# A change to a kernel

A Trainium2 kernel in Tile for eight cores. Each change is traced through the code before it is run; then its result is given, and at the end why.

## The reference

~~~python
import numpy as np
import jax
import jax.numpy as jnp
def _softmax(x, axis=-1):
    return jax.nn.softmax(x, axis=axis)
def _gelu(x):
    return jax.nn.gelu(x, approximate=True)
def _silu(x):
    return jax.nn.silu(x)
def _sigmoid(x):
    return jax.nn.sigmoid(x)
def _layernorm(x, axis=-1, eps=1e-05):
    m = jnp.mean(x, axis=axis, keepdims=True)
    v = jnp.var(x, axis=axis, keepdims=True)
    return (x - m) / jnp.sqrt(v + eps)
def _scatter_add(tgt, idx, src, axis=0):
    return tgt.at[idx].add(src)
def _segment_sum(src, seg, n):
    return jax.ops.segment_sum(src, seg, n)
kernel_name = 'mk_flamingo_gated_d1_seqx_r4_00dab9'
def setup_float32(seed: int=0):
    np.random.seed(seed)
    _w = jnp.asarray
    def _rec_inputs():
        import jax
        import jax.numpy as jnp
        _rk = jax.random.key(0)
        x = 7.22e-05 + 1 * jax.random.normal(jax.random.fold_in(_rk, 1), (4, 512, 512), jnp.float32)
        _lenS = 512 - jax.random.randint(jax.random.fold_in(_rk, 7), (4,), 0, max(1, 512 // 4) + 1, jnp.int32)
        _lenS2 = 512 - jax.random.randint(jax.random.fold_in(_rk, 8), (4,), 0, max(1, 512 // 4) + 1, jnp.int32)
        _ctx_512P = jax.random.normal(jax.random.fold_in(_rk, 11), (4, 16, 128), jnp.float32)
        _ctx_512c = jax.random.dirichlet(jax.random.fold_in(_rk, 511), 0.3 * jnp.ones((16,), jnp.float32), (4, 512))
        _ctx_512t = jnp.einsum('bsk,bkd->bsd', _ctx_512c, _ctx_512P)
        _ctx_512t = _ctx_512t * jax.lax.rsqrt(jnp.mean(jnp.square(_ctx_512t)) + 1e-12) * 0.953939
        ctx_512 = -0.000514642 + 1.00011 * (_ctx_512t + 0.3 * jax.random.normal(jax.random.fold_in(_rk, 611), (4, 512, 128), jnp.float32))
        _g = jax.random.normal(jax.random.fold_in(_rk, 9001), (2, 1), jnp.float32)
        _g = jnp.sign(_g) * jnp.maximum(jnp.abs(_g), 1.0) + (_g == 0) * 1.0
        g_xattn = _g[0]
        g_ffn = _g[1]
        return (x, ctx_512, g_xattn, g_ffn)
    x, ctx_512, g_xattn, g_ffn = _rec_inputs()
    def _L0_xattn_setup():
        import jax, jax.numpy as jnp
        import numpy as np
        B, S, H, NH, L = (2, 512, 512, 16, 128)
        HD = H // NH
        key = jax.random.key(0)
        k1, k2, k3, k4, k5 = jax.random.split(key, 5)
        scale = 0.02
        return {'q': jax.random.normal(k1, (B, S, H), dtype=jnp.float32), 'latent_kv': jax.random.normal(k2, (B, S, L), dtype=jnp.float32), 'Wq': jax.random.normal(k3, (H, H), dtype=jnp.float32) * scale, 'Wkv_expand': jax.random.normal(k4, (2 * H, L), dtype=jnp.float32) * scale, 'Wout': jax.random.normal(k5, (H, H), dtype=jnp.float32) * scale}
    _L0_xattn_all = _L0_xattn_setup()
    _L0_xattn_in = {k: v for k, v in _L0_xattn_all.items() if k in ('Wq', 'Wkv_expand', 'Wout')}
    del _L0_xattn_all
    def _L0_ffn_setup():
        import jax, jax.numpy as jnp
        import numpy as np
        BF16 = jnp.bfloat16
        E4M3 = jnp.float8_e4m3fn
        FEATURES = 512
        HIDDEN = 2048
        B, S = (4, 512)
        def _qdot(x, w, out_dtype=BF16):
            return jnp.dot(x.astype(E4M3), w.astype(E4M3), preferred_element_type=out_dtype)
        key = jax.random.key(0)
        k1, k2, k3 = jax.random.split(key, 3)
        x = jax.random.normal(k1, (B, S, FEATURES), dtype=BF16)
        w_gating = jax.random.normal(k2, (2, FEATURES, HIDDEN), dtype=jnp.float32) / np.sqrt(FEATURES)
        w_linear = jax.random.normal(k3, (HIDDEN, FEATURES), dtype=jnp.float32) / np.sqrt(HIDDEN)
        return {'x': x, 'w_gating': w_gating, 'w_linear': w_linear}
    _L0_ffn_all = _L0_ffn_setup()
    _L0_ffn_in = {k: v for k, v in _L0_ffn_all.items() if k in ('w_gating', 'w_linear')}
    del _L0_ffn_all
    return {'x': x, 'ctx_512': ctx_512, 'g_xattn': g_xattn, 'g_ffn': g_ffn, 'L0_xattn_Wq': _L0_xattn_in['Wq'], 'L0_xattn_Wkv_expand': _L0_xattn_in['Wkv_expand'], 'L0_xattn_Wout': _L0_xattn_in['Wout'], 'L0_ffn_w_gating': _L0_ffn_in['w_gating'], 'L0_ffn_w_linear': _L0_ffn_in['w_linear']}
def reference_float32(x, ctx_512, g_xattn, g_ffn, L0_xattn_Wq, L0_xattn_Wkv_expand, L0_xattn_Wout, L0_ffn_w_gating, L0_ffn_w_linear):
    import jax
    import jax.numpy as jnp
    def _L0_xattn_ref(q, latent_kv, Wq, Wkv_expand, Wout):
        import jax, jax.numpy as jnp
        import numpy as np
        B, S, H, NH, L = (2, 512, 512, 16, 128)
        HD = H // NH
        b, sq, _ = q.shape
        sk = latent_kv.shape[1]
        qp = q @ Wq.T
        kv = latent_kv @ Wkv_expand.T
        k, v = jnp.split(kv, 2, axis=-1)
        qh = qp.reshape(b, sq, NH, HD).transpose(0, 2, 1, 3)
        kh = k.reshape(b, sk, NH, HD).transpose(0, 2, 1, 3)
        vh = v.reshape(b, sk, NH, HD).transpose(0, 2, 1, 3)
        inv_sqrt_d = 1.0 / jnp.sqrt(jnp.float32(HD))
        scores = jnp.einsum('bhqd,bhkd->bhqk', qh, kh) * inv_sqrt_d
        causal = jnp.tril(jnp.ones((sq, sk), dtype=bool))
        scores = jnp.where(causal, scores, jnp.finfo(scores.dtype).min)
        attn = jax.nn.softmax(scores, axis=-1)
        out = jnp.einsum('bhqk,bhkd->bhqd', attn, vh)
        out = out.transpose(0, 2, 1, 3).reshape(b, sq, H)
        return out @ Wout.T
    def _L0_ffn_ref(x, w_gating, w_linear):
        import jax, jax.numpy as jnp
        import numpy as np
        BF16 = jnp.bfloat16
        E4M3 = jnp.float8_e4m3fn
        FEATURES = 512
        HIDDEN = 2048
        B, S = (4, 512)
        def _qdot(x, w, out_dtype=BF16):
            return jnp.dot(x.astype(E4M3), w.astype(E4M3), preferred_element_type=out_dtype)
        ff_gate = _qdot(x, w_gating[0])
        gate_value = jax.nn.gelu(ff_gate)
        ff1 = _qdot(x, w_gating[1])
        activations = gate_value * ff1
        outputs = _qdot(activations, w_linear)
        return outputs
    x = x + jnp.tanh(g_xattn[0]) * _L0_xattn_ref(_layernorm(x, axis=-1), ctx_512, L0_xattn_Wq, L0_xattn_Wkv_expand, L0_xattn_Wout)
    x = x + jnp.tanh(g_ffn[0]) * _L0_ffn_ref(_layernorm(x, axis=-1), L0_ffn_w_gating, L0_ffn_w_linear)
    return x
_drawn_inputs = setup_float32
def setup_float32(seed=0):
    import zlib
    import numpy as np
    out = dict(_drawn_inputs(seed))
    spreads = {}
    factors = {'L0_xattn_Wq': 13.393}
    for name, (base, spread) in spreads.items():
        noise = np.random.default_rng([zlib.crc32(name.encode()), seed]).standard_normal(out[name].shape)
        drawn = base * np.exp(spread * noise) if base else spread * noise
        out[name] = jnp.asarray(drawn.astype(out[name].dtype))
    for name, factor in factors.items():
        out[name] = (out[name] * factor).astype(out[name].dtype)
    return out
def setup_inputs():
    return {k: jnp.asarray(v).astype(jnp.bfloat16) for k, v in setup_float32(0).items()}
def reference(**inputs):
    out = reference_float32(**{k: v.astype(jnp.float32) for k, v in inputs.items()})
    return jax.tree.map(lambda v: v.astype(jnp.bfloat16), out)
~~~

## The kernel

This version passes the check below.

~~~python
import numpy as np
import ml_dtypes
import concourse.tile as tile
import concourse.bass as bass
from concourse import mybir
from concourse.masks import make_identity
from concourse.libnrt import ArmIdentity
from concourse.kernels.custom_comms.operand import get_peer_info
ALL = ("core_a", "core_b", "hbm")
BF = mybir.dt.bfloat16
F32 = mybir.dt.float32
U16 = mybir.dt.uint16
I32 = mybir.dt.int32
ALU = mybir.AluOpType
ACT = mybir.ActivationFunctionType
POOL = mybir.EngineType.Pool
GUARD = [mybir.EngineType.PE, mybir.EngineType.Activation, mybir.EngineType.DVE, POOL, mybir.EngineType.SP]
SCALE = float(1.0 / np.sqrt(np.float32(32.0)))
EPS = 1e-5
MIN16 = 1.5 * 2.0 ** -6
def input_shard_spec():
    return {
        "x": (("core_a", "core_b"), None, None),
        "ctx_512": (("core_a", "core_b"), None, None),
        "L0_ffn_w_gating": (None, None, ALL),
        "L0_ffn_w_linear": (ALL, None),
    }
class Quant:
    def __init__(self, nc, tmp, out, in_, shape, tag, eng=None):
        self.nc, self.out, self.in_, self.eng = nc, out, in_, eng or nc.vector
        self.t = tmp.tile([128] + shape, U16, name="qt" + tag)
        self.m = tmp.tile([128] + shape, BF, name="qm" + tag)
        self.k = 0
    def step(self, n=1):
        for _ in range(n):
            if self.k == 0:
                self.nc.vector.tensor_scalar(out=self.t[:], in0=self.in_.bitcast(U16), scalar1=0x7F80, scalar2=0x40,
                                             op0=ALU.bitwise_and, op1=ALU.bitwise_or)
            elif self.k == 1:
                self.nc.vector.tensor_scalar(out=self.m[:], in0=self.t[:].bitcast(BF), scalar1=MIN16, scalar2=16.0,
                                             op0=ALU.max, op1=ALU.mult)
            elif self.k == 2:
                self.eng.tensor_tensor(out=self.t[:].bitcast(BF), in0=self.in_, in1=self.m[:], op=ALU.add)
            elif self.k == 3:
                self.eng.tensor_tensor(out=self.out, in0=self.t[:].bitcast(BF), in1=self.m[:], op=ALU.subtract)
            self.k += 1
        return self
def kernel(tc, ins, outs):
    nc = tc.nc
    x, ctx = ins["x"], ins["ctx_512"]
    wq, wkv, wout = ins["L0_xattn_Wq"], ins["L0_xattn_Wkv_expand"], ins["L0_xattn_Wout"]
    wg, wl = ins["L0_ffn_w_gating"], ins["L0_ffn_w_linear"]
    gx, gf = ins["g_xattn"], ins["g_ffn"]
    out = outs[0]
    groups = [list(range(8))]
    pid = nc.sync.partition_id()
    par = nc.sync.snap(pid % 2)
    tri = (np.arange(128)[:, None] <= (2 * np.arange(64)[None, :] + np.arange(2)[:, None, None]))
    mask_d = nc.inline_tensor(np.concatenate([tri, tri], axis=2).astype(ml_dtypes.bfloat16), name="mask_tri")
    low = np.where(np.arange(256)[None, None, :] <= (2 * np.arange(128)[None, :, None] + np.arange(2)[:, None, None]),
                   3e38, -3e38)
    low_d = nc.inline_tensor(low.astype(ml_dtypes.bfloat16), name="mask_low")
    with (
        tc.sbuf_pool(name="const", bufs=1) as const,
        tc.sbuf_pool(name="work", bufs=2) as work,
        tc.sbuf_pool(name="qtmp", bufs=2) as qtmp,
        tc.sbuf_pool(name="ffn", bufs=4) as ffn,
        tc.sbuf_pool(name="ffn0", bufs=1) as ffn0,
        tc.sbuf_pool(name="qts", bufs=3) as qts,
        tc.sbuf_pool(name="wk1", bufs=1) as wk1,
        tc.sbuf_pool(name="wtmp", bufs=4) as wtmp,
        tc.psum_pool(name="ps_t", bufs=2) as ps_t,
        tc.psum_pool(name="ps_a", bufs=2) as ps_a,
        tc.psum_pool(name="ps_s", bufs=2) as ps_s,
        tc.manual_schedule(engines={mybir.EngineType.PE, mybir.EngineType.Activation, mybir.EngineType.DVE, POOL}),
    ):
        ctx_sb = const.tile([128, 4, 128], BF, name="ctx_sb")
        nc.scalar.dma_start(out=ctx_sb[:], in_=ctx[0].rearrange("(p k) f -> p k f", p=128))
        wq_sb = const.tile([128, 4, 512], BF, name="wq_sb")
        wqv = wq.rearrange("(k p) f -> p k f", p=128)
        nc.scalar.dma_start(out=wq_sb[:, 0:2], in_=wqv[:, 0:2])
        x_sb = const.tile([128, 2, 512], BF, name="x_sb")
        xv = x[0].rearrange("(b p two) d -> p b two d", p=128, two=2)
        wkv_sb = const.tile([128, 8, 128], BF, name="wkv_sb")
        nc.sync.dma_start(out=x_sb[:, 0, :], in_=xv[:, 0, bass.ds(par, 1), :].rearrange("p o d -> p (o d)"))
        nc.sync.dma_start(out=wkv_sb[:], in_=wkv.rearrange("(p k) f -> p k f", p=128))
        nc.sync.dma_start(out=x_sb[:, 1, :], in_=xv[:, 1, bass.ds(par, 1), :].rearrange("p o d -> p (o d)"))
        nc.sync.dma_start(out=wq_sb[:, 2:4], in_=wqv[:, 2:4])
        wg_sb = const.tile([128, 2, 4, 256], BF, name="wg_sb")
        for g in range(2):
            nc.sync.dma_start(out=wg_sb[:, g], in_=wg[g].rearrange("(k p) f -> p k f", p=128))
        mask = const.tile([128, 128], BF, name="mask")
        nc.sync.dma_start(out=mask[:], in_=mask_d[bass.ds(par, 1)].rearrange("o p c -> p (o c)"))
        wout_sb = const.tile([128, 4, 512], BF, name="wout_sb")
        nc.sync.dma_start(out=wout_sb[:], in_=wout.rearrange("(k p) f -> p k f", p=128))
        wl_sb = const.tile([128, 2, 512], BF, name="wl_sb")
        nc.sync.dma_start(out=wl_sb[:], in_=wl.rearrange("(k p) f -> p k f", p=128))
        g_sb = const.tile([128, 2], BF, name="g_sb")
        nc.sync.dma_start(out=g_sb[:, 0:1], in_=gx.rearrange("(o a) -> o a", o=1).to_broadcast((128, 1)))
        nc.sync.dma_start(out=g_sb[:, 1:2], in_=gf.rearrange("(o a) -> o a", o=1).to_broadcast((128, 1)))
        low_sb = const.tile([128, 256], BF, name="low_sb")
        nc.sync.dma_start(out=low_sb[:], in_=low_d[bass.ds(par, 1)].rearrange("o p c -> p (o c)"))
        pid2 = nc.partition_id(engines=[mybir.EngineType.SP, mybir.EngineType.Activation, POOL])
        warm = const.tile([128, 512], BF, name="warm")
        nc.vector.memset(warm[:], 0.0)
        ones = const.tile([128, 1], BF, name="ones")
        nc.gpsimd.memset(ones[:], 1.0)
        neghalf = const.tile([128, 1], F32, name="neghalf")
        nc.gpsimd.memset(neghalf[:], -0.5)
        ident = const.tile([128, 128], BF, name="ident")
        make_identity(nc, ident[:])
        ones2 = const.tile([2, 128], BF, name="ones2")
        nc.gpsimd.memset(ones2[:], 1.0)
        qpad = const.tile([128, 4, 4, 256], BF, name="qpad")
        for g in range(4):
            nc.gpsimd.memset(qpad[:, g].bitcast(F32), 0.0)
        v1 = const.tile([128, 4, 16, 33], BF, name="v1")
        nc.gpsimd.memset(v1[:, :, :, 32:33], 1.0)
        attn = tc.sbuf_pool(name="attn", bufs=1)
        attn_p = attn.__enter__()
        P = [attn_p.tile([128, 16, 256], BF, name="P0"), attn_p.tile([128, 16, 512], BF, name="P1")]
        for b in range(2):
            nc.gpsimd.memset(P[b][:, :, 0:64].bitcast(F32), 0.0)
        warm_e = const.tile([128, 1], F32, name="warm_e")
        nc.scalar.activation(out=warm_e[:], in_=warm[:, 0:1], func=ACT.Exp)
        th = const.tile([128, 2], F32, name="th")
        pw = ps_s.tile([128, 1024], F32, name="s")
        def fill(n):
            for _ in range(n):
                nc.tensor.matmul(pw[:, 0:512], lhsT=warm[:, 0:128], rhs=warm[:], start=True, stop=True)
        def transposes(srcs):
            pt = ps_t.tile([128, 1024], BF, name="pt")
            for i, s in enumerate(srcs):
                nc.tensor.transpose(pt[0:s.shape[1], i * 128:(i + 1) * 128], s, ident[:])
            return pt
        def layernorm_tail(st, name):
            mv = work.tile([128, 2], F32, name=name + "mv")
            ve = work.tile([128, 1], F32, name=name + "ve")
            rstd = work.tile([128, 1], F32, name=name + "rs")
            nc.vector.bn_aggr(out=mv[:], in_=st[:])
            nc.vector.tensor_scalar(out=ve[:], in0=mv[:, 1:2], scalar1=EPS, scalar2=None, op0=ALU.add)
            nc.gpsimd.tensor_tensor(out=rstd[:], in0=ve[:], in1=neghalf[:], op=ALU.pow)
            return mv[:, 0:1], rstd[:]
        def layernorm_stats(src, name):
            st = work.tile([128, 6], F32, name=name + "st")
            nc.vector.bn_stats(out=st[:], in_=src)
            return layernorm_tail(st, name)
        kT = const.tile([128, 4, 512], BF, name="kT")
        wqT = const.tile([128, 4, 512], BF, name="wqT")
        woutT = const.tile([128, 4, 512], BF, name="woutT")
        xnT = const.tile([128, 4, 256], BF, name="xnT")
        ctxT = const.tile([128, 512], BF, name="ctxT")
        wkvT = const.tile([128, 1024], BF, name="wkvT")
        def kproj(g, copy=nc.scalar.copy):
            pk = ps_a.tile([128, 512], F32, name="pa")
            nc.tensor.matmul(pk[:], lhsT=wkvT[:, g * 128:(g + 1) * 128], rhs=ctxT[:], start=True, stop=True)
            copy(out=kT[:, g, :], in_=pk[:])
        def vproj(k, copy):
            pv = ps_a.tile([128, 512], F32, name="pa")
            nc.tensor.matmul(pv[:], lhsT=ctxT[:, k * 128:(k + 1) * 128], rhs=wkvT[:, 512:1024], start=True, stop=True)
            copy(out=v1[:, k, :, 0:32], in_=pv[:].rearrange("p (h d) -> p h d", d=32))
        def wT(dst, src, g, copy):
            pt = transposes([src[:, g, i * 128:(i + 1) * 128] for i in range(4)])
            copy(out=dst[:, :, g * 128:(g + 1) * 128], in_=pt[:, :512].rearrange("p (i o) -> p i o", i=4))
        def wT2_pe(src, i):
            return transposes([src[:, o, (i + j) * 128:(i + j + 1) * 128] for j in range(2) for o in range(4)])
        def wT2_copy(dst, pt, i, copy):
            copy(out=dst[:, i:i + 2, :].rearrange("p i o -> p (i o)"), in_=pt[:])
        def qproj(b, gs):
            n = len(gs)
            pq = ps_a.tile([128, 512], F32, name="pa")
            for j, g in enumerate(gs):
                for i in range(4):
                    nc.tensor.matmul(pq[:, j * 128:(j + 1) * 128], lhsT=wqT[:, i, g * 128:(g + 1) * 128],
                                     rhs=xnT[:, i, b * 128:(b + 1) * 128], start=(i == 0), stop=(i == 3))
            qT = qts.tile([128, 4, 128], BF, name="qT")
            nc.scalar.copy(out=qT[:, :n].rearrange("p g q -> p (g q)"), in_=pq[:, :n * 128])
            return qT
        def qpads(b, gs, qT):
            for h in range(4):
                rows = slice(32 * h, 32 * h + 32)
                nc.vector.tensor_copy(out=qpad[rows, gs[0]:gs[-1] + 1, h, b * 128:(b + 1) * 128],
                                      in_=qT[rows, :len(gs)])
        def mask_mul(dst, n):
            nc.vector.tensor_tensor(out=dst[:, :, 64:192], in0=dst[:, :, 64:192],
                                    in1=mask[:].unsqueeze(1).to_broadcast((128, n, 128)), op=ALU.mult)
        def scores0(g):
            s = ps_s.tile([128, 1024], F32, name="s")
            for h in range(4):
                o = (h // 2) * 512 + (h % 2) * 192
                nc.tensor.matmul(s[:, o:o + 64], lhsT=kT[:, g, 128:256], rhs=qpad[:, g, h, 64:128],
                                 start=True, stop=True)
                nc.tensor.matmul(s[:, o + 64:o + 192], lhsT=kT[:, g, 0:128], rhs=qpad[:, g, h, 0:128],
                                 start=True, stop=True)
            dst = P[0][:, 4 * g:4 * g + 4]
            nc.scalar.activation(
                out=dst[:, :, 64:256].rearrange("p (b h) c -> p b h c", b=2),
                in_=s[:].rearrange("p (b c) -> p b c", b=2)[:, :, :384].rearrange("p b (h c) -> p b h c", h=2),
                func=ACT.Exp, scale=SCALE)
        def mask0(g):
            mask_mul(P[0][:, 4 * g:4 * g + 4], 4)
        def scores1(i):
            g, hp = i // 2, i % 2
            s = ps_s.tile([128, 1024], F32, name="s")
            for j in range(2):
                h, o = 2 * hp + j, 512 * j
                for kb, c, q0, n in ((3, 0, 192, 64), (2, 64, 128, 128), (1, 192, 128, 128), (0, 320, 128, 128)):
                    nc.tensor.matmul(s[:, o + c:o + c + n], lhsT=kT[:, g, kb * 128:(kb + 1) * 128],
                                     rhs=qpad[:, g, h, q0:q0 + n], start=True, stop=True)
            nc.scalar.activation(out=P[1][:, 2 * i:2 * i + 2, 64:512],
                                 in_=s[:].rearrange("p (b c) -> p b c", b=2)[:, :, :448], func=ACT.Exp, scale=SCALE)
        def mask1(i):
            mask_mul(P[1][:, 2 * i:2 * i + 2], 2)
        at2 = const.tile([128, 2, 512], BF, name="at")
        at = [at2[:, b].rearrange("p (h d) -> p h d", h=16) for b in range(2)]
        rec = const.tile([128, 2, 16], F32, name="rec")
        def av(b, half):
            norms((av_mm(b, half),))
        def norms(avs):
            for b, half, pov in avs:
                nc.vector.reciprocal(out=rec[:, b, half * 8:half * 8 + 8].unsqueeze(2), in_=pov[:, :, 32:33])
            for b, half, pov in avs:
                rc = rec[:, b, half * 8:half * 8 + 8]
                nc.vector.tensor_tensor(out=at[b][:, half * 8:half * 8 + 8, :], in0=pov[:, :, 0:32],
                                        in1=rc.unsqueeze(2).to_broadcast((128, 8, 32)), op=ALU.mult)
        def av_mm(b, half):
            n = 2 * b + 2
            po = ps_a.tile([128, 512], F32, name="pa")
            pov = po[:, :264].rearrange("p (h c) -> p h c", c=33)
            for h8 in range(8):
                hh = half * 8 + h8
                for j in range(n):
                    nc.tensor.matmul(pov[:, h8, :], lhsT=P[b][:, hh, j * 128:(j + 1) * 128],
                                     rhs=v1[:, n - 1 - j, hh, :], start=(j == 0), stop=(j == n - 1))
            return b, half, pov
        flag = const.tile([1, 1], I32, name="flag")
        def count_safe():
            ok = work.tile([128, 32], BF, name="ok")
            rv = rec[:].rearrange("p b h -> p (b h)")
            nc.vector.tensor_scalar(out=ok[:], in0=rv, scalar1=1e-15, scalar2=None, op0=ALU.is_ge)
            nc.vector.scalar_tensor_tensor(out=ok[:], in0=rv, scalar=1e15, in1=ok[:], op0=ALU.is_le, op1=ALU.mult)
            return ok
        def sum_safe(ok):
            pc = ps_t.tile([128, 512], F32, name="pt")
            nc.tensor.matmul(pc[0:1, 0:32], lhsT=ones[:], rhs=ok[:], start=True, stop=True)
            return pc
        def set_flag(pc):
            with nc.allow_low_precision("a count of at most 4096"):
                nc.vector.tensor_reduce(out=flag[:], in_=pc[0:1, 0:32], axis=mybir.AxisListType.X, op=ALU.add)
        def safe_attention(i):
            qs, ks = P[0][:, 4, :], P[0][:, 8:10, :].rearrange("p a c -> p (a c)")
            vs = P[0][:, 10, 0:132].rearrange("p (k c) -> p k c", k=4)
            nc.vector.tensor_copy(out=qs, in_=qpad[:].rearrange("p g h q -> p (g h) q")[:, bass.ds(i, 1), :]
                                  .rearrange("p o q -> p (o q)"))
            nc.vector.tensor_copy(out=ks, in_=kT[:, bass.ds(i // 4, 1), :].rearrange("p o k -> p (o k)"))
            nc.vector.tensor_copy(out=vs, in_=v1[:, :, bass.ds(i, 1), :].rearrange("p k o c -> p k (o c)"))
            mx = work.tile([128, 2], F32, name="mx")
            for b in range(2):
                kn = 256 * (b + 1)
                sv = ps_a.tile([128, 512], F32, name="pa")[:, 0:kn]
                nc.tensor.matmul(sv, lhsT=qs[:, b * 128:(b + 1) * 128], rhs=ks[:, 0:kn], start=True, stop=True)
                nc.vector.tensor_tensor(out=sv[:, kn - 256:kn], in0=sv[:, kn - 256:kn], in1=low_sb[:], op=ALU.min)
                nc.vector.tensor_reduce(out=mx[:, b:b + 1], in_=sv, axis=mybir.AxisListType.X, op=ALU.max)
            nm = work.tile([128, 2, 2], BF, name="nm")
            nc.vector.tensor_scalar(out=nm[:, :, 0], in0=mx[:], scalar1=-1.0, scalar2=None, op0=ALU.mult)
            nc.vector.scalar_tensor_tensor(out=nm[:, :, 1], in0=mx[:], scalar=-1.0, in1=nm[:, :, 0],
                                           op0=ALU.mult, op1=ALU.subtract)
            pt = transposes([nm[:, b] for b in range(2)])
            mT = work.tile([2, 256], BF, name="mT")
            nc.vector.tensor_copy(out=mT[:], in_=pt[0:2, 0:256])
            for b in range(2):
                s = ps_a.tile([128, 512], F32, name="pa")
                n, q0 = 2 * b + 2, b * 128
                w = n * 128 - 64
                for k in range(n):
                    lo, hi, q = (0, 64, q0 + 64) if k == 0 else (k * 128 - 64, k * 128 + 64, q0)
                    nc.tensor.matmul(s[:, lo:hi], lhsT=ones2[:], rhs=mT[:, q:q0 + 128], start=True, stop=False)
                    nc.tensor.matmul(s[:, lo:hi], lhsT=ks[:, (n - 1 - k) * 128:(n - k) * 128],
                                     rhs=qs[:, q:q0 + 128], start=False, stop=True)
                dst = P[b][:, 0:1, :]
                nc.scalar.activation(out=dst[:, 0, 64:64 + w], in_=s[:, 0:w], func=ACT.Exp, scale=SCALE)
                nc.vector.tensor_scalar(out=dst[:, :, 64:192], in0=dst[:, :, 64:192], scalar1=3e38, scalar2=None,
                                        op0=ALU.min)
                mask_mul(dst, 1)
                po = ps_a.tile([128, 512], F32, name="pa")
                for j in range(n):
                    nc.tensor.matmul(po[:, 0:33], lhsT=P[b][:, 0, j * 128:(j + 1) * 128], rhs=vs[:, n - 1 - j, :],
                                     start=(j == 0), stop=(j == n - 1))
                rc = work.tile([128, 1], F32, name="rc")
                nc.vector.reciprocal(out=rc[:], in_=po[:, 32:33])
                nc.vector.tensor_scalar(out=at[b][:, bass.ds(i, 1), :].rearrange("p o d -> p (o d)"), in0=po[:, 0:32],
                                        scalar1=rc[:], scalar2=None, op0=ALU.mult)
        def safe_tail(b):
            atf, xb = P[0][:, 4:6, :].rearrange("p a c -> p (a c)"), P[0][:, 6:8, :].rearrange("p a c -> p (a c)")
            nc.vector.tensor_copy(out=atf, in_=at2[:, bass.ds(b, 1), :].rearrange("p o d -> p (o d)"))
            nc.vector.tensor_copy(out=xb, in_=x_sb[:, bass.ds(b, 1), :].rearrange("p o d -> p (o d)"))
            pt = transposes([atf[:, i * 128:(i + 1) * 128] for i in range(4)])
            aT = P[0][:, 8:10, :].rearrange("p a c -> p (a c)")
            nc.vector.tensor_copy(out=aT, in_=pt[:, :512])
            po = ps_a.tile([128, 512], F32, name="pa")
            for i in range(4):
                nc.tensor.matmul(po[:], lhsT=aT[:, i * 128:(i + 1) * 128], rhs=woutT[:, i, :],
                                 start=(i == 0), stop=(i == 3))
            y = wk1.tile([128, 512], F32, name="y")
            nc.vector.scalar_tensor_tensor(out=y[:], in0=po[:], scalar=th[:, 0:1], in1=xb, op0=ALU.mult, op1=ALU.add)
            nc.vector.tensor_copy(out=x1[:, bass.ds(b, 1), :].rearrange("p o d -> p (o d)"), in_=y[:])
            xq = round_rows(y[:], *layernorm_stats(y[:], "l2"))
            pt = transposes([xq[:, i * 128:(i + 1) * 128] for i in range(4)])
            nc.vector.tensor_copy(out=xqT[:, bass.ds(b, 1), :].rearrange("p o d -> p (o d)"), in_=pt[:, :512])
        attnT = const.tile([128, 2, 512], BF, name="attnT")
        x1 = const.tile([128, 2, 512], F32, name="x1")
        xqT = const.tile([128, 2, 512], BF, name="xqT")
        xqs = {}
        HALVES = [slice(0, 256), slice(256, 512)]
        def at_transpose(b):
            for half in range(2):
                pt = transposes([at2[:, b, i * 128:(i + 1) * 128] for i in (2 * half, 2 * half + 1)])
                nc.vector.tensor_copy(out=attnT[:, b, HALVES[half]], in_=pt[:, :256])
        def outproj(b):
            pas = [ps_a.tile([128, 512], F32, name="pa")[:, 0:256] for _ in HALVES]
            for pa, cs in zip(pas, HALVES):
                for i in range(4):
                    nc.tensor.matmul(pa, lhsT=attnT[:, b, i * 128:(i + 1) * 128], rhs=woutT[:, i, cs],
                                     start=(i == 0), stop=(i == 3))
            return pas
        def residual(b, pas):
            for pa, cs in zip(pas, HALVES):
                nc.vector.scalar_tensor_tensor(out=x1[:, b, cs], in0=pa, scalar=th[:, 0:1],
                                               in1=x_sb[:, b, cs], op0=ALU.mult, op1=ALU.add)
            st = work.tile([128, 2, 6], F32, name="l2sth")
            for i, cs in enumerate(HALVES):
                nc.vector.bn_stats(out=st[:, i, :], in_=x1[:, b, cs])
            xqs[b] = layernorm_tail(st, "l2")
        def round_x(b, between=lambda: None):
            xqs[b] = round_rows(x1[:, b, :], *xqs[b], between)
        def round_rows(src, mean, rstd, between=lambda: None):
            xn = wk1.tile([128, 512], F32, name="xn2")
            t = wk1.tile([128, 512], I32, name="x2t")
            m = wk1.tile([128, 512], F32, name="x2m")
            r = wk1.tile([128, 512], F32, name="x2r")
            xq = work.tile([128, 512], BF, name="xq")
            for cs in HALVES:
                nc.vector.tensor_scalar(out=xn[:, cs], in0=src[:, cs], scalar1=mean, scalar2=rstd,
                                        op0=ALU.subtract, op1=ALU.mult)
            for cs in HALVES:
                nc.vector.tensor_scalar(out=t[:, cs], in0=xn[:, cs].bitcast(I32), scalar1=0x7F800000,
                                        scalar2=0x00400000, op0=ALU.bitwise_and, op1=ALU.bitwise_or)
            for cs in HALVES:
                nc.vector.tensor_scalar(out=m[:, cs], in0=t[:, cs].bitcast(F32), scalar1=MIN16, scalar2=2.0 ** 20,
                                        op0=ALU.max, op1=ALU.mult)
            for cs in HALVES:
                nc.vector.tensor_tensor(out=r[:, cs], in0=xn[:, cs], in1=m[:, cs], op=ALU.add)
            between()
            for cs in HALVES:
                nc.vector.tensor_tensor(out=xq[:, cs], in0=r[:, cs], in1=m[:, cs], op=ALU.subtract)
            return xq
        def xq_transpose(b):
            xq = xqs[b]
            pt = transposes([xq[:, i * 128:(i + 1) * 128] for i in range(4)])
            for cs in HALVES:
                nc.vector.tensor_copy(out=xqT[:, b, cs], in_=pt[:, cs])
        wgq = [const.tile([128, 2, 4, 128], BF, name=f"wgq{h}") for h in range(2)]
        wlq = const.tile([128, 1024], BF, name="wlq")
        wgall = const.tile([128, 16, 1024], BF, name="wga")
        wga = [wgall[:, 8 * h:8 * h + 8, :] for h in range(2)]
        wla = const.tile([128, 8, 1024], BF, name="wla")
        def quant_wg(h, g):
            return Quant(nc, wtmp, wgq[h][:, g], wg_sb[:, g, :, h * 128:(h + 1) * 128], [4, 128], "w", nc.gpsimd)
        def quant_wl(i):
            return Quant(nc, wtmp, wlq[:, i * 512:(i + 1) * 512].rearrange("p (k f) -> p k f", k=4),
                         wl_sb[:, i, :].rearrange("p (k f) -> p k f", k=4), [4, 128], "w", nc.gpsimd)
        def xn_transpose(b, xn):
            pt = transposes([xn[:, i * 128:(i + 1) * 128] for i in range(4)])
            nc.vector.tensor_copy(out=xnT[:, :, b * 128:(b + 1) * 128],
                                  in_=pt[:, :512].rearrange("p (i c) -> p i c", i=4))
        def normed(b, st):
            xn = work.tile([128, 512], BF, name="xn")
            nc.vector.tensor_scalar(out=xn[:], in0=x_sb[:, b, :], scalar1=st[0], scalar2=st[1],
                                    op0=ALU.subtract, op1=ALU.mult)
            return xn
        srcs = [wgq[0][:].rearrange("p g k f -> p (g k f)"), wgq[1][:].rearrange("p g k f -> p (g k f)"), wlq[:]]
        dsts = [wga[0], wga[1], wla[:]]
        incs = {}
        def broadcast(i):
            incs[i] = cc.remote_dma_broadcast_einops(dsts[i], srcs[i], remote_sem=cc.sems[i], repeat="R p f -> S p R f")
        aq = [const.tile([128, 16, 128], BF, name=f"aq{b}") for b in range(2)]
        class Gate:
            def __init__(self, b, u, js=(0, 1, 2, 3)):
                self.b, self.h, self.rr, self.js = b, u // 2, u % 2, js
                self.s = ps_s.tile([128, 1024], F32, name="s")
            def mm(self, *js):
                for j in js:
                    w = wga[self.h][:, 4 * self.rr + j, :].rearrange("p (g k f) -> p g k f", g=2, k=4)
                    for g in range(2):
                        o = g * 512 + self.js.index(j) * 128
                        for k in range(4):
                            nc.tensor.matmul(self.s[:, o:o + 128], lhsT=w[:, g, k, :],
                                             rhs=xqT[:, self.b, k * 128:(k + 1) * 128],
                                             start=(k == 0), stop=(k == 3))
                return self
            def gelu(self):
                if self.b == 0:
                    c = 8 * self.h + 4 * self.rr
                    self.ge, self.f1 = [t[:, c:c + 4, :].rearrange("p c q -> p (c q)") for t in (ge0, f10)]
                else:
                    self.ge, self.f1 = [ffn.tile([128, 512], BF, name=n)[:] for n in ("ge", "f1")]
                nc.scalar.activation(out=self.ge, in_=self.s[:, 0:512], func=ACT.Gelu_apprx_tanh)
                nc.scalar.copy(out=self.f1, in_=self.s[:, 512:1024])
                return self
            def quants(self, eng=None):
                c = 8 * self.h + 4 * self.rr
                q = Quant(nc, qtmp, aq[self.b][:, c:c + 4, :].rearrange("p c t -> p (c t)"), self.f1, [512], "a", eng)
                mul = lambda: nc.vector.tensor_tensor(out=self.f1, in0=self.f1, in1=self.ge, op=ALU.mult)
                return [mul] + [q.step] * 4
            def last(self):
                ge = ffn.tile([128, 256], BF, name="geh")
                nc.scalar.activation(out=ge[:], in_=self.s[:, 0:256], func=ACT.Gelu_apprx_tanh)
                a = ffn.tile([128, 256], BF, name="ah")
                nc.vector.tensor_tensor(out=a[:], in0=self.s[:, 512:768], in1=ge[:], op=ALU.mult)
                c = 8 * self.h + 4 * self.rr + self.js[0]
                return Quant(nc, qtmp, aq[self.b][:, c:c + 2, :].rearrange("p c t -> p (c t)"), a[:], [256], "h")
        def together(units, engs=(None, None)):
            for steps in zip(*[u.quants(e) for u, e in zip(units, engs)]):
                for step in steps:
                    step()
        o_sb = [const.tile([128, 512], BF, name=f"o{b}") for b in range(2)]
        class Down:
            def __init__(self, b, c0, n):
                self.b, self.c0, self.n = b, c0, n
                self.py = ps_a.tile([128, 512], F32, name="pa")
            def mm(self, lo, hi):
                for c in range(lo, hi):
                    h, r = c // 8, c % 8
                    nc.tensor.matmul(self.py[:, :self.n], lhsT=aq[self.b][:, c, :],
                                     rhs=wla[:, r, h * 512 + self.c0:h * 512 + self.c0 + self.n],
                                     start=(c == 0), stop=(c == 15))
                return self
            def out(self):
                cs = slice(self.c0, self.c0 + self.n)
                nc.vector.scalar_tensor_tensor(out=o_sb[self.b][:, cs], in0=self.py[:, :self.n], scalar=th[:, 1:2],
                                               in1=x1[:, self.b, cs], op0=ALU.mult, op1=ALU.add)
        ge0 = ffn0.tile([128, 16, 128], BF, name="ge0")
        f10 = ffn0.tile([128, 16, 128], BF, name="f10")
        def safe_gate(c):
            s = ps_a.tile([128, 512], F32, name="pa")
            w = P[1][:, 4:6, :].rearrange("p a c -> p (a c)")
            nc.vector.tensor_copy(out=w, in_=wgall[:, bass.ds(c, 1), :].rearrange("p o c -> p (o c)"))
            for g in range(2):
                for k in range(4):
                    nc.tensor.matmul(s[:, g * 128:g * 128 + 128], lhsT=w[:, g * 512 + k * 128:g * 512 + (k + 1) * 128],
                                     rhs=xqT[:, 0, k * 128:(k + 1) * 128], start=(k == 0), stop=(k == 3))
            for t, o, f in ((ge0, 0, ACT.Gelu_apprx_tanh), (f10, 128, ACT.Copy)):
                nc.scalar.activation(out=t[:, bass.ds(c, 1), :].rearrange("p o q -> p (o q)"), in_=s[:, o:o + 128], func=f)
        with tc.collective(replica_groups=groups, shared_outs=dsts, sems=3) as cc:
            fill(5)
            pt = transposes([ctx_sb[:, k, :] for k in range(4)])
            nc.vector.tensor_copy(out=ctxT[:].rearrange("f (p k) -> f p k", k=4),
                                  in_=pt[:, :512].rearrange("f (k p) -> f p k", k=4))
            wT(wqT, wq_sb, 0, nc.scalar.copy)
            wT(wqT, wq_sb, 1, nc.scalar.copy)
            st0 = layernorm_stats(x_sb[:, 0, :], "l1")
            fill(1)
            pt = transposes([wkv_sb[:, k, :] for k in range(8)])
            wkvTv = wkvT[:].rearrange("f (p k) -> f p k", k=8)
            ptv = pt[:].rearrange("f (k p) -> f p k", k=8)
            nc.scalar.copy(out=wkvTv[:, 0:64, :], in_=ptv[:, 0:64, :])
            fill(1)
            st1 = work.tile([128, 6], F32, name="l1st")
            nc.vector.bn_stats(out=st1[:], in_=x_sb[:, 1, :])
            xn0 = normed(0, st0)
            st1 = layernorm_tail(st1, "l1")
            xn_transpose(0, xn0)
            kproj(0)
            qt01 = qproj(0, (0, 1))
            nc.vector.tensor_copy(out=wkvTv[:, 64:128, :], in_=ptv[:, 64:128, :])
            xn1 = normed(1, st1)
            wT(wqT, wq_sb, 2, nc.scalar.copy)
            kproj(1)
            qpads(0, (0, 1), qt01)
            wT(wqT, wq_sb, 3, nc.vector.tensor_copy)
            scores0(0)
            q00 = quant_wg(0, 0).step(4)
            kproj(2, nc.vector.tensor_copy)
            qt23 = qproj(0, (2, 3))
            qpads(0, (2, 3), qt23)
            scores0(1)
            mask0(0)
            q01 = quant_wg(0, 1).step(4)
            broadcast(0)
            xn_transpose(1, xn1)
            vproj(0, nc.vector.tensor_copy)
            kproj(3)
            scores0(2)
            mask0(1)
            scores0(3)
            ptw0 = wT2_pe(wout_sb, 0)
            nc.scalar.activation(out=th[:], in_=g_sb[:], func=ACT.Tanh)
            vproj(1, nc.scalar.copy)
            qt1 = qproj(1, (0, 1, 2, 3))
            mask0(2)
            mask0(3)
            wT2_copy(woutT, ptw0, 0, nc.vector.tensor_copy)
            q10 = quant_wg(1, 0).step(4)
            ptw1 = wT2_pe(wout_sb, 2)
            wT2_copy(woutT, ptw1, 2, nc.scalar.copy)
            avs = [av_mm(0, 0), av_mm(0, 1)]
            qpads(1, (0, 1, 2, 3), qt1)
            norms(avs)
            scores1(0)
            scores1(1)
            at_transpose(0)
            scores1(2)
            q11 = quant_wg(1, 1).step(4)
            broadcast(1)
            ql0 = quant_wl(0).step(2)
            pas = outproj(0)
            scores1(3)
            residual(0, pas)
            ql0.step(2)
            vproj(2, nc.scalar.copy)
            mask1(0)
            mask1(1)
            mask1(2)
            scores1(4)
            vproj(3, nc.scalar.copy)
            scores1(5)
            round_x(0, lambda: mask1(3))
            scores1(6)
            scores1(7)
            avs = av_mm(1, 0)
            xq_transpose(0)
            for i in (4, 5):
                mask1(i)
            norms([avs])
            for i in (6, 7):
                mask1(i)
            quant_wl(1).step(4)
            broadcast(2)
            for i in range(2):
                cc.wait_inc(cc.sems[i], incs[i], acquire=[dsts[i]])
            us = [Gate(0, 0).mm(0, 1)]
            av(1, 1)
            us[0].mm(2, 3).gelu()
            cc.wait_inc(cc.sems[2], incs[2], acquire=[dsts[2]])
        at_transpose(1)
        ok = count_safe()
        us.append(Gate(0, 1).mm(0))
        pas = outproj(1)
        pc = sum_safe(ok)
        us[1].mm(1, 2, 3).gelu()
        us.append(Gate(0, 2).mm(0, 1, 2, 3).gelu())
        us.append(Gate(0, 3).mm(0, 1, 2))
        residual(1, pas)
        set_flag(pc)
        safe = nc.values_load(flag[:], engines=GUARD, min_val=0, max_val=4096)
        round_x(1)
        xq_transpose(1)
        us[3].mm(3).gelu()
        with tc.If(safe < 4096, preferred_fallthrough_block=False):
            with tc.For_i(0, 16) as i:
                safe_attention(i)
            with tc.For_i(0, 2) as b:
                safe_tail(b)
            with tc.For_i(0, 16) as c:
                safe_gate(c)
        attn.__exit__(None, None, None)
        together(us[0:2])
        together(us[2:4])
        vs = [Gate(1, u).mm(0, 1, 2, 3).gelu() for u in range(3)]
        together(vs[0:2], (None, nc.gpsimd))
        together(vs[2:3])
        Down(0, 0, 512).mm(0, 16).out()
        qa = Gate(1, 3, (0, 1)).mm(0, 1).last().step(3)
        qb = Gate(1, 3, (2, 3)).mm(2, 3).last()
        qa.step()
        qb.step(4)
        da, db = Down(1, 0, 256), Down(1, 256, 256)
        da.mm(0, 14)
        db.mm(0, 4)
        da.mm(14, 16).out()
        db.mm(4, 16).out()
        PIECES = [(0, 0, 512), (1, 0, 256), (1, 256, 256)]
        recv_pool = tc.sbuf_pool(name="recv", bufs=1)
        recv_p = recv_pool.__enter__()
        recv = [recv_p.tile([128, 4, 2, n], BF, name=f"recv{i}") for i, (b, c0, n) in enumerate(PIECES)]
        outv = out.rearrange("b (k p two) d -> p b k two d", p=128, two=2)
        with tc.collective(replica_groups=groups, shared_outs=[r[:] for r in recv], sems=len(PIECES)) as cc:
            for part in ((0,), (1, 2)):
                for arm in tc.SwitchCoreId([POOL], n=128):
                    rank = arm.logical % 8
                    dst = next(a for a in map(lambda k: ArmIdentity(k, n=128), range(128))
                               if a.logical == arm.logical - rank)
                    if rank == 0:
                        if part[0] == 0:
                            cc.wait_entry_barrier(synchronizes=[r[:] for r in recv])
                        total = 0
                        for k in range(128):
                            a = ArmIdentity(k, n=128)
                            if a.logical // 8 == arm.logical // 8 and a.logical != arm.logical:
                                total += get_peer_info(a.pa, arm.pa).peer_dma_mask.bit_count()
                        for i in part:
                            cc.wait_inc(cc.sems[i], total, acquire=[recv[i][:]])
                    else:
                        info = get_peer_info(arm.pa, dst.pa)
                        for i in part:
                            b, c0, n = PIECES[i]
                            cc.remote_dma(recv[i][:, rank // 2, rank % 2, :], o_sb[b][:, c0:c0 + n],
                                          remote_sem=cc.sems[i], pid=dst.pa.pnc, routing_id=dst.pa.rid,
                                          dma_engine_mask=info.peer_dma_mask)
                with tc.If(pid2 == 0):
                    own = nc.gpsimd if part[0] else nc.sync
                    for i in part:
                        b, c0, n = PIECES[i]
                        own.dma_start(out=outv[:, 0, b, 0, c0:c0 + n], in_=o_sb[b][:, c0:c0 + n])
                    for i in part:
                        b, c0, n = PIECES[i]
                        cs = slice(c0, c0 + n)
                        if part[0] == 0:
                            e1, e2, e3 = nc.scalar, nc.scalar, nc.sync
                        else:
                            e1, e2, e3 = nc.sync, nc.gpsimd, nc.scalar
                        nc.sync.dma_start(out=outv[:, 0, b, 1, cs], in_=recv[i][:, 0, 1, :])
                        for bb, e in ((1, e1), (2, e2), (3, e3)):
                            e.dma_start(out=outv[:, bb, b, :, cs], in_=recv[i][:, bb, :, :])
        recv_pool.__exit__(None, None, None)
~~~

## The check

Each version is built for the chip and then run in the instruction-level simulator with its race detector on. The run must end, and the outputs must be finite and agree with the reference within bounds. A version can fail by a data race, a semaphore race, a deadlock, NaN or inf, wrong values, a read of memory that it has not written, or a refusal by the build. The simulator fills memory that was never written with NaN and refuses most reads of bytes that still belong to an earlier tile. Tile gives a tile its slot at its first write; tiles of one tag take their slots in the order in which the code first writes them, while other ready work may be reordered; a deadlock over slots is found when the kernel is built.

## Change 1, to the kernel above

~~~diff
--- before.py
+++ after.py
@@ -335,18 +335,19 @@
             xqs[b] = round_rows(x1[:, b, :], *xqs[b], between)
         def round_rows(src, mean, rstd, between=lambda: None):
             xn = wk1.tile([128, 512], F32, name="xn2")
-            t = wk1.tile([128, 512], I32, name="x2t")
-            m = wk1.tile([128, 512], F32, name="x2m")
-            r = wk1.tile([128, 512], F32, name="x2r")
+            t = wk1.tile([128, 512], U16, name="x2t")
+            m = wk1.tile([128, 512], BF, name="x2m")
+            r = wk1.tile([128, 512], BF, name="x2r")
+            hi = xn[:].bitcast(U16).rearrange("p (c two) -> p c two", two=2)[:, :, 1]
             xq = work.tile([128, 512], BF, name="xq")
             for cs in HALVES:
                 nc.vector.tensor_scalar(out=xn[:, cs], in0=src[:, cs], scalar1=mean, scalar2=rstd,
                                         op0=ALU.subtract, op1=ALU.mult)
             for cs in HALVES:
-                nc.vector.tensor_scalar(out=t[:, cs], in0=xn[:, cs].bitcast(I32), scalar1=0x7F800000,
-                                        scalar2=0x00400000, op0=ALU.bitwise_and, op1=ALU.bitwise_or)
+                nc.vector.tensor_scalar(out=t[:, cs], in0=hi[:, cs], scalar1=0x7F80,
+                                        scalar2=0x40, op0=ALU.bitwise_and, op1=ALU.bitwise_or)
             for cs in HALVES:
-                nc.vector.tensor_scalar(out=m[:, cs], in0=t[:, cs].bitcast(F32), scalar1=MIN16, scalar2=2.0 ** 20,
+                nc.vector.tensor_scalar(out=m[:, cs], in0=t[:, cs].bitcast(BF), scalar1=MIN16, scalar2=16.0,
                                         op0=ALU.max, op1=ALU.mult)
             for cs in HALVES:
                 nc.vector.tensor_tensor(out=r[:, cs], in0=xn[:, cs], in1=m[:, cs], op=ALU.add)
@@ -501,9 +502,9 @@
             mask0(3)
             wT2_copy(woutT, ptw0, 0, nc.vector.tensor_copy)
             q10 = quant_wg(1, 0).step(4)
+            avs = [av_mm(0, 0), av_mm(0, 1)]
             ptw1 = wT2_pe(wout_sb, 2)
             wT2_copy(woutT, ptw1, 2, nc.scalar.copy)
-            avs = [av_mm(0, 0), av_mm(0, 1)]
             qpads(1, (0, 1, 2, 3), qt1)
             norms(avs)
             scores1(0)
@@ -524,10 +525,11 @@
             scores1(4)
             vproj(3, nc.scalar.copy)
             scores1(5)
-            round_x(0, lambda: mask1(3))
+            mask1(3)
             scores1(6)
+            avs = av_mm(1, 0)
             scores1(7)
-            avs = av_mm(1, 0)
+            round_x(0)
             xq_transpose(0)
             for i in (4, 5):
                 mask1(i)
~~~

### Trace

1. The diff, hunk by hunk.
   - Hunk 1 (`round_rows`): `t` goes from I32 to U16, and `m` and `r` from F32 to BF. A new view `hi` covers the odd 16-bit words of `xn`. The constants become 0x7F80, 0x40 and 16.0. Tags touched: wk1 `x2t`, `x2m`, `x2r`.
   - Hunk 2: `avs = [av_mm(0, 0), av_mm(0, 1)]` moves ahead of `ptw1 = wT2_pe(wout_sb, 2)` and its ACT copy. Tags touched: PSUM `pa` and `pt`, two slots each.
   - Hunk 3: `mask1(3)` leaves `round_x(0, ...)` and now stands alone before `scores1(6)`. `av_mm(1, 0)` moves ahead of `scores1(7)`. `round_x(0)` moves behind `scores1(7)`. Touched: P[1], `pa`, `s`, and the wk1 tiles.

2. Does the `hi` view address the right bytes? `xn` is [128, 512] F32. Read as U16 it is [128, 1024], and the rearrange gives [128, 512, 2]. Index 1 is the upper half of each little-endian word: sign, eight exponent bits and seven mantissa bits. `hi[:, 0:256]` covers words 1, 3, ..., 511, and these lie within the bytes that `xn[:, 0:256]` occupies. The second half ends at word 1023, the last one. A size-changing bitcast already stands in `qpad[:, g].bitcast(F32)`, though in the other direction. Two-byte elements start at byte 2, a multiple of two, as the Trainium skill's SBUF page requires for operand start. The view steps only along the partition.

3. `hi` is built before `xn` is written. Is that a read too early? It is only an access pattern. The first instruction that reads it is the second loop's `in0=hi[:, cs]`, which follows both writes `out=xn[:, cs]` on the DVE in code order. Those are accesses to the same tile, so Tile puts a dependency there. No stale or unwritten word is read.

4. Are the new operands legal? The and/or runs U16 in, U16 out with integer scalars, the form of `Quant` step 0. The Trainium skill's page on DVE operands says a uint16 stream is zero-extended in raw-bit mode and its low 16 bits are written back, so `(w & 0x7F80) | 0x40` is exact. The max/mult reads `t` as BF and writes BF. The add mixes F32 and BF inputs with BF output; `last()` does the same with F32 `self.s` and BF `ge` into BF `a`. Inputs are converted to fp32 internally. All tiles are in SBUF and start at partition 0, so no two inputs start in different quadrants.

5. Does the rounding still land on the e4m3 grid? Let |xn| be in [2^e, 2^(e+1)).
   - Before: m = 1.5·2^(e+20), and the fp32 spacing there is 2^(e+20-23) = 2^(e-3).
   - Now: t = 1.5·2^e and m = 1.5·2^(e+4) = 24·2^e. The bf16 spacing in [16, 32)·2^e is 2^(e+4-7) = 2^(e-3), the same grid.
   - The sum stays between 22·2^e and 26·2^e, inside that binade for both signs.
   - m itself has one fraction bit and is exact in bf16.

6. The small end: `max` with MIN16 = 1.5·2^-6 gives m = 1.5·2^-2, whose bf16 spacing is 2^-9, the e4m3 subnormal step. The sign is cleared by the mask, so negative inputs do not fall into the `max`. For xn = 0, t is a tiny subnormal and the `max` lifts it.

7. Is there double rounding? The fp32 sum has spacing 2^(e+4-23) = 2^(e-19), then it is rounded to 2^(e-3). Only an input within 2^(e-20) of a midpoint can come out on the other neighbour. That is about one part in 2^16 of the inputs, by one fp8 step each, negligible beside the bf16 output. `r - m` is a multiple of 2^(e-3) of at most 2^(e+1), at most four significant bits, exact in BF `xq`. Values agree.

8. `safe_tail` also calls `round_rows(y[:], ...)`. `y` is F32 [128, 512], `xn` is again the F32 tile, and `hi` is rebuilt in the call. wk1 has one slot per tag, and each tile's last reader precedes the next tile's first write on DVE. The tiles shrink, so space is not a concern.

9. Hunk 2, data. `av_mm(0, ·)` has n = 2 and reads P[0] and `v1[:, 1]`, `v1[:, 0]`. The v1 blocks come from `vproj(0, ...)` and `vproj(1, ...)`, both earlier. P[0] heads 0..15 come from `scores0(0..3)`, then `mask0(0..3)`, all above the new place. Columns 0:64 are zeroed by GpSimd at the start. Every source is written earlier in code.

10. Hunk 2, slots. The previous `pa` tiles are vproj(1) and qproj(1). Their ACT copies, `copy(out=v1...)` and `nc.scalar.copy(out=qT...)`, both precede. Could PE and ACT block one another? PE now runs av_mm(0,0), av_mm(0,1), then the ptw1 transposes. av_mm waits for DVE's mask0(3), which waits for ACT's scores0(3) exponential, placed before the ptw1 copy on ACT. ptw1's `pt` slot was that of xn_transpose(1), whose DVE copy is long before. The ACT copy of ptw1 waits only on PE. DVE's `norms(avs)` comes after `qpads(1, ...)`, whose qt1 is ready. All edges run backwards in code; no cycle.

11. The second `pt` tile of `at_transpose(0)` needs ptw1's slot. Its release is the ACT copy, still before `scores1(0)`. Closed. `woutT` is complete before `outproj(0)`.

12. Hunk 3: does av_mm(1, 0) now read anything unmasked? half = 0 reads hh = 0..7. `scores1(i)` writes heads 2i and 2i+1, so i = 0..3 supply 0..7. mask1(0), (1), (2) and now `mask1(3)` are all above it. Its v1 blocks 3..0 are filled by vproj(0), vproj(1), vproj(2) and vproj(3), also above. `scores1(7)` writes heads 14 and 15, and `scores1(6)` writes 12 and 13: disjoint. No write follows the read unordered.

13. Slots there: `pa` order is outproj(0) ×2, vproj(2), vproj(3), av_mm(1,0), av(1,1), outproj(1) ×2. av_mm(1,0) takes vproj(2)'s slot, freed by an ACT copy before scores1(4). The later outproj(1) needs `norms([avs])` and av(1,1)'s norms, both earlier on DVE. The sequence of `pa` first writes is unchanged. `s` tiles also keep their order; scores1(7) takes the slot that scores1(5)'s activation frees.

14. Cross-engine wait there: PE holds scores1(7) behind av_mm(1,0), which waits for DVE mask1(3). Before mask1(3), DVE has residual(0), ql0's steps and mask1(0..2), none depending on scores1(7). DVE's round_x(0) needs only `x1` and `xqs[0]` from residual(0). `xq_transpose(0)` follows round_x(0), so `xqs[0]` is already the rounded tile and not the (mean, rstd) pair. The name `avs` is not reassigned before `norms([avs])`.

15. Semaphores and collectives: `broadcast(2)`, the `wait_inc` calls and the second collective keep their places; `wlq` and `wgq` writers are untouched.

16. Weighing. No slot cycle, unmasked read or grid error was found. The riskiest new access is the strided `hi` read of `xn`, closed by the preceding `out=xn[:, cs]` writes and the spacing 2^(e-3) of step 5. What remains is a builder objection to the narrowing bitcast, which no line suggests. The forecast is that the version passes.

Verdict before the run: it passes the check (chance of passing: 92 in 100).

### Result

The version passed the check.

## Why change 1 passed

A near version gave wrong values:

~~~text
AssertionError: relative error 2.055436e-02 > 2e-2
assert 0.020554362238317133 < 0.02
~~~

From that version to this one:

~~~diff
--- before.py
+++ after.py
@@ -335,8 +335,9 @@
             xqs[b] = round_rows(x1[:, b, :], *xqs[b], between)
         def round_rows(src, mean, rstd, between=lambda: None):
-            xn = wk1.tile([128, 512], BF, name="xn2")
+            xn = wk1.tile([128, 512], F32, name="xn2")
             t = wk1.tile([128, 512], U16, name="x2t")
             m = wk1.tile([128, 512], BF, name="x2m")
             r = wk1.tile([128, 512], BF, name="x2r")
+            hi = xn[:].bitcast(U16).rearrange("p (c two) -> p c two", two=2)[:, :, 1]
             xq = work.tile([128, 512], BF, name="xq")
             for cs in HALVES:
@@ -344,5 +345,5 @@
                                         op0=ALU.subtract, op1=ALU.mult)
             for cs in HALVES:
-                nc.vector.tensor_scalar(out=t[:, cs], in0=xn[:, cs].bitcast(U16), scalar1=0x7F80,
+                nc.vector.tensor_scalar(out=t[:, cs], in0=hi[:, cs], scalar1=0x7F80,
                                         scalar2=0x40, op0=ALU.bitwise_and, op1=ALU.bitwise_or)
             for cs in HALVES:
@@ -502,7 +503,7 @@
             wT2_copy(woutT, ptw0, 0, nc.vector.tensor_copy)
             q10 = quant_wg(1, 0).step(4)
+            avs = [av_mm(0, 0), av_mm(0, 1)]
             ptw1 = wT2_pe(wout_sb, 2)
             wT2_copy(woutT, ptw1, 2, nc.scalar.copy)
-            avs = [av_mm(0, 0), av_mm(0, 1)]
             qpads(1, (0, 1, 2, 3), qt1)
             norms(avs)
@@ -525,8 +526,9 @@
             vproj(3, nc.scalar.copy)
             scores1(5)
-            round_x(0, lambda: mask1(3))
+            mask1(3)
             scores1(6)
+            avs = av_mm(1, 0)
             scores1(7)
-            avs = av_mm(1, 0)
+            round_x(0)
             xq_transpose(0)
             for i in (4, 5):
~~~

The riskiest place is the rounding of the normalised rows to the e4m3 grid, which the reference does straight from float32. The line that keeps it right is `xn = wk1.tile([128, 512], F32, name="xn2")`. The exponent comes from the upper halves through `hi`, while the add still reads the full `xn[:, cs]`. The sum lies in [22, 26]·2^e, where bf16 spacing is 2^(e-3), the e4m3 step. The fp32 internal sum, spacing 2^(e-19), can disturb only inputs within 2^(e-20) of a midpoint, a band of 2^-16 of them.

The near version declared `xn` as BF. Its values were first rounded to spacing 2^(e-7), so a band of 2^(e-7) in every 2^(e-3), one input in 16, landed on a midpoint. About half of those, one in 32, then likely went to the wrong neighbour, a whole e4m3 step away. The message, 2.055e-2 against 2e-2, fits that modest excess. The `hi` lines read the exponent from the float32 `xn` instead of from the BF one, and the remaining differing lines only reorder work. The rule comes from the reference's `astype(E4M3)` and the kernel's arithmetic; the fp32 internal compute is the Trainium skill's, on VectorE. The moves keep their sources: `mask1(3)` stands above `avs = av_mm(1, 0)`, and `mask0(3)` above `avs = [av_mm(0, 0), av_mm(0, 1)]`.

On a chip. No chip run of this version is shown, and a pass in the simulator leaves that open.

The trace in hindsight. The forecast was right. Steps 5 and 7 decided it: the same grid, and a double-rounding band of 2^-16, which recounts correctly. They did not name the F32 `xn` as the line on which that band rests, though step 7's figure depends on it. One step has a false detail. Step 14 says "Before mask1(3), DVE has residual(0), ql0's steps and mask1(0..2)", but `quant_wl` passes `nc.gpsimd`, so only the first two of `ql0`'s four steps run on DVE; the two after `residual(0, pas)` run on Pool. The conclusion of no cycle stands. The pass settles the open doubt of step 16 over the narrowing bitcast.

To carry over. When a magic-number rounding to a narrow grid is moved to bf16, check that the value entering the add is still float32, and work out what share of inputs an earlier rounding can put on a grid midpoint.
